# A change to a kernel

A Trainium2 kernel in raw Bass. Each change is traced through the code before it is run; then its result is given, and at the end why.

## The inputs

From the reference program:

~~~python
kernel_name = 'mk_perceiver_d1_seqx_r2_c3dde8'
~~~

The reference program's inputs, by name, type and shape:

~~~text
x: float32 [1, 512, 512]
ctx_768: float32 [1, 8192, 384]
L0_xattn_Wq: float32 [512, 512]
L0_xattn_bq: float32 [512]
L0_xattn_Wk: float32 [384, 512]
L0_xattn_bk: float32 [512]
L0_xattn_Wv: float32 [384, 512]
L0_xattn_bv: float32 [512]
L0_xattn_W1: float32 [512, 1024]
L0_xattn_b1: float32 [1024]
L0_xattn_W2: float32 [1024, 512]
L0_xattn_b2: float32 [512]
L0_attn_Wqkv: float32 [512, 1536]
L0_attn_Wout: float32 [512, 512]
L0_ffn_w_gate: float32 [1408, 512]
L0_ffn_w_up: float32 [1408, 512]
L0_ffn_w_down: float32 [512, 1408]
~~~

## The kernel

This version passes the check below. Parts that the changes do not touch are left out, as marked.

~~~python
from contextlib import ExitStack
import numpy as np
import concourse.bass as bass
from concourse import mybir
ALU = mybir.AluOpType
ACT = mybir.ActivationFunctionType
AX = mybir.AxisListType
F32 = mybir.dt.float32
F16 = mybir.dt.float16
BF16 = mybir.dt.bfloat16
U32 = mybir.dt.uint32
P = 128
T = 512
D = 512
TT = T // P
# ... lines 16 to 20 left out
HD = D // H
G = 4
# ... lines 23 to 31 left out
QB = 16
WSCALE = 256.0
PRODUCTS = ((0, 0), (0, 1), (1, 0))
SCALE = float(HD) ** -0.5
# ... lines 36 to 40 left out
S_BANKS = 3
# ... lines 42 to 47 left out
EARLY = (DK + 1) * 3 * D + DK * D + 2 * T + 3 * P
# ... lines 49 to 54 left out
        self.eng, self.sem, self.n, self.moving = eng, sem, 0, 0
# ... lines 56 to 61 left out
    def wait(self):
        self.eng.wait_ge(self.sem, self.n + self.moving)
# ... lines 64 to 66 left out
def wait(eng, sem, value):
    if not (isinstance(value, int) and value <= 0):
        eng.wait_ge(sem, value)
def constants():
    half = HD // 2
    theta = (1.0 / np.float32(10000.0) ** (np.arange(half, dtype=np.float32) / np.float32(half))).astype(np.float32)
    freqs = np.arange(T, dtype=np.float32)[None, :] * np.tile(theta, 2 * HG)[:, None]
    rot = np.zeros((P, P), np.float32)
    for h in range(HG):
        for d in range(half):
            rot[h * HD + d + half, h * HD + d] = -1.0
            rot[h * HD + d, h * HD + d + half] = 1.0
    q, k = np.arange(P)[:, None], np.arange(P)[None, :]
    return {
        "cos": np.cos(freqs).astype(np.float32),
        "sin": np.sin(freqs).astype(np.float32),
        "rot": rot,
# ... lines 84 to 88 left out
def perceiver(nc, a, out):
    with ExitStack() as whole:
# ... lines 91 to 96 left out
        k_dram = nc.dram_tensor("k_scratch", [H, 2 * HD, M], F16)
        v_dram = nc.dram_tensor("v_scratch", [H, P, M // P, HD], F32)
        o_dram = nc.dram_tensor("o_scratch", [H * HD, T], F32)
        wq_dram = [nc.dram_tensor(f"fp4_{n}", [2, P, INNER * D // P], F16) for n in ("gate", "up", "down")]
        sb = sb_in(whole)
        x = sb("x", [P, TT, D])
        ident = sb("ident", [P, P])
        identh = sb("identh", [P, P], F16)
# ... lines 105 to 128 left out
        def shifted(piece, chunk, *matrices):
# ... lines 130 to 132 left out
            for n, c in matrices:
                halves = room[:, at:at + n * c].bitcast(F16).rearrange("p (n s c) -> p n s c", n=n, s=2)
# ... lines 135 to 139 left out
        q_stack = piece([H, T], F16)
# ... lines 141 to 144 left out
        neg_max = piece([2, TT], F16)
# ... lines 146 to 148 left out
        xnT_q = piece([DK, T])
        qf = piece([G, T])
        b2 = piece([D])
        xattn = whole.enter_context(ExitStack())
        k_first = sb_in(xattn)("k_first", [P, M + CHK], F16)
# ... lines 154 to 158 left out
        pv_sum = piece([2, T])
        V_EARLY = M // P - 2 * BT
        sem = sem_in(xattn)
# ... lines 162 to 177 left out
        def layer_norm_vector(dve, chain, var_ready, sd_ready, k, xn, xn_ready, first=0, tiles=range(TT)):
# ... lines 179 to 192 left out
            for t in tiles:
                nc.vector.tensor_scalar(xn[:, t, :], x[:, t, :], mv[:, t, 0:1], r2[:, t:t + 1],
                                        ALU.subtract, ALU.mult).then_inc(xn_ready, 1)
# ... lines 196 to 204 left out
        with ExitStack() as st:
# ... lines 206 to 208 left out
            w_hi = sb("w_hi", [P, 2, CK, D], F16)
            w_lo = sb("w_lo", [P, 2, CK, D], F16)
            bq = sb("bq", [P, G])
            bk = sb("bk", [P, G])
            q_hi = sb("q_hi", [P, G, T], F16)
            q_lo = sb("q_lo", [P, G, T], F16)
            yT_hi = sb("yT_hi", [P, 2, CK, BLK], F16)
            yT_lo = sb("yT_lo", [P, 2, CK, BLK], F16)
            k_hi = sb("k_hi", [P, 2, G, BLK], F16)
            k_lo = sb("k_lo", [P, 2, G, BLK], F16)
# ... lines 219 to 228 left out
            w_out = sb("w_out", [P, 3, 2, UN], F16)
# ... lines 230 to 292 left out
            def _(sp):
# ... lines 294 to 308 left out
                def store_keys(i, u):
                    wait(sp, klo_ready, (2 * i + u + 1) * G)
                    wait(sp, khi_ready, (2 * i + u + 1) * G)
                    for at, half in enumerate((k_hi, k_lo, k_hi)):
                        sp.dma_start(k_first[at * HD:(at + 1) * HD, (2 * i + u) * BLK:(2 * i + u + 1) * BLK],
                                     half[0:HD, u, 0]).then_inc(k_out[u], 16)
# ... lines 315 to 407 left out
            def _(act):
                for w in range(2):
                    act.wait_ge(cross_in[w], 16)
                    nc.scalar.activation(w_hi[:, w], wkv[:, w], ACT.Copy, scale=WSCALE).then_inc(wsplit_hi, 1)
                    if w == 0:
                        act.wait_ge(yT_ready, 1)
                        nc.scalar.activation(yT_hi[:, 0], yT_ps[:], ACT.Copy).then_inc(yhi_ready, 1)
                act.wait_ge(bias_in, 32)
                def keys_out(i, u):
                    for g in range(G):
# ... lines 418 to 422 left out
                        nc.scalar.activation(kf[:, g % 2], k_ps[:, g % 2], ACT.Identity, bias=bk[:, g:g + 1],
                                             scale=1.0 / WSCALE).then_inc(kf_ready, 1)
                        nc.scalar.activation(k_hi[:, u, g], k_ps[:, g % 2], ACT.Identity, bias=bk[:, g:g + 1],
                                             scale=1.0 / WSCALE).then_inc(khi_ready, 1)
                def y_high(i, u):
                    wait(act, yT_ready, 2 * i + u + 2)
                    wait(act, v_ready, (2 * i + u) * BT)
                    nc.scalar.activation(yT_hi[:, 1 - u], yT_ps[:], ACT.Copy).then_inc(yhi_ready, 1)
                def values_out(i, u, tiles=range(BT)):
                    for t in tiles:
# ... lines 433 to 435 left out
                        nc.scalar.activation(v[:, u, :, t, :], v_ps[:, t % 2].rearrange("p (h d) -> p h d", d=HD),
                                             ACT.Copy, scale=1.0 / WSCALE).then_inc(vs_ready, 1)
# ... lines 438 to 445 left out
                for k in range(DK):
                    act.wait_ge(turned, k + 1)
                    nc.scalar.activation(xnT_q[:, k], v_ps[:, k % 2], ACT.Copy).then_inc(turned_out, 1)
# ... lines 449 to 463 left out
                nc.scalar.activation(q_stack[KROWS:KROWS + 1, 0, :], pre_ps[KROWS:KROWS + 1, :], ACT.Copy).then_inc(row_set, 1)
            @block.vector
            def _(dve):
                chain = Chain(dve, dve_chain)
                for w in range(2):
                    dve.wait_ge(wsplit_hi, w + 1)
                    nc.vector.scalar_tensor_tensor(out=w_lo[:, w].rearrange("p k n -> p (k n)"),
                                                   in0=wkv[:, w].rearrange("p k n -> p (k n)"), scalar=WSCALE,
                                                   in1=w_hi[:, w].rearrange("p k n -> p (k n)"),
                                                   op0=ALU.mult, op1=ALU.subtract).then_inc(wsplit_lo, 1)
                    if w == 0:
                        dve.wait_ge(yhi_ready, 1)
                        nc.vector.tensor_tensor(yT_lo[:, 0], yT_ps[:], yT_hi[:, 0], ALU.subtract).then_inc(ylo_ready, 1)
                dve.wait_ge(ident_in, 16)
                nc.vector.tensor_copy(identh[:], ident[:]).then_inc(const_ready, 1)
                def key_low(i, u, g):
# ... lines 480 to 482 left out
                    nc.vector.tensor_tensor(k_lo[:, u, g], kf[:, g % 2], k_hi[:, u, g], ALU.subtract).then_inc(klo_ready, 1)
                def y_low(i, u):
                    wait(dve, yhi_ready, 2 * i + u + 2)
                    nc.vector.tensor_tensor(yT_lo[:, 1 - u], yT_ps[:], yT_hi[:, 1 - u], ALU.subtract).then_inc(ylo_ready, 1)
# ... lines 487 to 502 left out
                def subtract(i, w):
                    wait(dve, wq_ready, 3 * i + w)
                    nc.vector.tensor_tensor(grid[:], qs[:], qr[:], ALU.subtract).then_inc(q_done, 1)
                def halves(i, w):
                    wait(dve, wq_ready, 3 * i + w + 1)
                    wait(dve, w_unit_out[w], 16 * i)
                    chain.link(nc.vector.tensor_scalar(w_out[:, w, 0], w_whole[:], WSCALE, None, ALU.mult))
                    nc.vector.scalar_tensor_tensor(out=w_out[:, w, 1], in0=w_whole[:], scalar=WSCALE, in1=w_out[:, w, 0],
                                                   op0=ALU.mult, op1=ALU.subtract).then_inc(halved, 1)
# ... lines 512 to 519 left out
                for w in range(3):
                    STEPS += [(scales, w)] + ([(halves, w - 1)] if w else []) + [(rounder, w), (add, w), (subtract, w)]
# ... lines 522 to 553 left out
                for g in range(G):
                    dve.wait_ge(qf_ready, g + 1)
                    dve.wait_ge(qhi_ready, g + 1)
                    nc.vector.tensor_tensor(q_lo[:, g], qf[:, g], q_hi[:, g], ALU.subtract).then_inc(qlo_ready, 1)
# ... lines 558 to 681 left out
        cos = piece([T])
        sin = piece([T])
        rot = piece([P])
# ... lines 685 to 689 left out
        with ExitStack() as st:
            stage = "attend_"
            sb, ps, sem = sb_in(st, stage), ps_in(st, stage), sem_in(st, stage)
            k_rest = sb("k_rest", [P, M - CHK], F16)
            prob = sb("prob", [P, PSLOTS, BT, T])
            vh_odd = sb("vh_odd", [P, M // P, HD])[:]
            vh = (vh_even, vh_odd)
            oT = sb("oT", [P, DK, T])
            oT_halves = sb("oT_halves", [P, 2, DK, T], F16)
            hT = sb("hT", [P, 2, T])
            hT_halves = k_first[:, 0:M].rearrange("p (s m t) -> p s m t", s=2, m=FM)
            piece = carve(early)
            piece([H, T], F16)
            sum_pool = piece([2, POOL_TILES * T])
            recip = sb("recip", [P, P])
            o_out = sb("o_out", [P, 2, P])
            banks = ps("banks", [P, S_BANKS + PRE_BANKS + 2, T])
            s_ps = banks[:, 0:S_BANKS]
# ... lines 708 to 773 left out
            def _(sp):
# ... lines 775 to 836 left out
                for dst, n in ((cos, "c_cos"), (sin, "c_sin"), (rot, "c_rot"), (mask, "c_mask")):
                    sp.dma_start(dst[:], a[n]).then_inc(const_in, 16)
            @block.tensor
            def _(pe):
# ... lines 841 to 865 left out
                def scores(i, s, q, t):
# ... lines 867 to 872 left out
                    for c in range(P // HD):
                        last = nc.tensor.matmul(s_ps[c * HD:(c + 1) * HD, s_bank[n], :], key_rows[:, c * HD:(c + 1) * HD],
# ... lines 875 to 898 left out
                def denominator(i, s):
# ... lines 900 to 906 left out
                    for n in range(tiles):
                        for t in range(TT):
                            last = nc.tensor.matmul(den_ps[t * HD:(t + 1) * HD, 0:P], ones[:],
                                                    sum_pool[:, s, n * T + t * P:n * T + (t + 1) * P],
# ... lines 911 to 1006 left out
            def _(act):
                def copy_row(h, bank):
                    act.wait_ge(row_ready, h + 1)
                    nc.scalar.activation(q_stack[KROWS:KROWS + 1, h, :], pre_ps[KROWS:KROWS + 1, bank, :],
                                         ACT.Copy).then_inc(row_set, 1)
                def read_pv(i, s):
# ... lines 1013 to 1015 left out
                    nc.scalar.activation(pv_sum[:, s], pv_ps[:], ACT.Copy).then_inc(pv_read, 1)
                O_HIGH_AT = (8, 10, 12)
                def head(i, s, first, last):
                    h = 2 * i + s
                    before = (i, 0) if s else (i - 1, 1)
                    for q in range(QUADS):
# ... lines 1022 to 1031 left out
                        for t in range(BT):
                            act.wait_ge(s_ready, BT * Q + t + 1)
                            nc.scalar.activation(prob[:, q % PSLOTS, t, :], s_ps[:, s_bank[BT * q + t]], ACT.Exp,
                                                 scale=SCALE).then_inc(p_ready, 1)
# ... lines 1036 to 1053 left out
                for m in range(FM):
                    act.wait_ge(h_ready, m + 1)
                    nc.scalar.activation(hT_halves[:, 0, m], banks[:, h_bank[m]], ACT.Relu, bias=b1[:, m:m + 1],
                                         scale=1.0 / WSCALE).then_inc(h_high, 1)
                    wait(act, h_low, m - 1)
                    nc.scalar.activation(hT[:, m % 2], banks[:, h_bank[m]], ACT.Relu, bias=b1[:, m:m + 1],
                                         scale=1.0 / WSCALE).then_inc(h_whole, 1)
            @block.vector
            def _(dve):
# ... lines 1063 to 1082 left out
                def split_weights(n):
# ... lines 1084 to 1088 left out
                    nc.vector.tensor_scalar(halves[:, 0], chunk, WSCALE, None, ALU.mult).then_inc(mlp_high, 1)
                    dve.wait_ge(mlp_high, n + 1)
                    nc.vector.scalar_tensor_tensor(out=halves[:, 1], in0=chunk, scalar=WSCALE, in1=halves[:, 0],
                                                   op0=ALU.mult, op1=ALU.subtract).then_inc(mlp_split, 1)
# ... lines 1093 to 1095 left out
                def sum_tiles(q):
                    sums = sum_pool[:, 1, 0:DVE_TILES * T].rearrange("p (n t) -> p n t", n=DVE_TILES)
# ... lines 1098 to 1107 left out
                def out_low(k):
                    dve.wait_ge(o_high, k + 1)
                    nc.vector.scalar_tensor_tensor(out=oT_halves[:, 1, k], in0=oT[:, k], scalar=bv[:, k:k + 1],
                                                   in1=oT_halves[:, 0, k], op0=ALU.add, op1=ALU.subtract).then_inc(o_low, 1)
                local_chunks = [(wqkv[:, k], wqkv_halves[:, k]) for k in range(DK)]
                def split_local(n):
# ... lines 1114 to 1117 left out
                    nc.vector.tensor_scalar(halves[:, 0], chunk, WSCALE, None, ALU.mult).then_inc(local_high, 1)
                    dve.wait_ge(local_high, n + 1)
                    nc.vector.scalar_tensor_tensor(out=halves[:, 1], in0=chunk, scalar=WSCALE, in1=halves[:, 0],
                                                   op0=ALU.mult, op1=ALU.subtract).then_inc(local_split, 1)
# ... lines 1122 to 1137 left out
                            if q < LAST_SUMMED:
                                sum_tiles(q)
                            if q in SPLIT_AT:
                                split_weights(SPLIT_AT.index(q))
                            if q in O_LOW_AT:
                                out_low(O_LOW_AT.index(q))
                head(0, 0, True, 2)
                head(0, 1, False, 2)
                for i in range(1, LASTPAIR):
                    head(i, 0, False, 2)
                    head(i, 1, False, 2)
                head(LASTPAIR, 0, False, 1)
                head(LASTPAIR, 1, False, 0)
                invert(LASTPAIR, 1)
                scale_out(LASTPAIR, 1, out_bank)
                split_weights(len(SPLIT_AT))
                out_low(DK - 1)
                for m in range(FM):
                    dve.wait_ge(h_whole, m + 1)
                    nc.vector.tensor_tensor(hT_halves[:, 1, m], hT[:, m % 2], hT_halves[:, 0, m], ALU.subtract).then_inc(h_low, 1)
                    if m == 0:
                        split_weights(len(SPLIT_AT) + 1)
                for t in range(TT):
                    split_local(t)
                    dve.wait_ge(y_ready, t + 1)
                    nc.vector.scalar_tensor_tensor(out=x[:, t], in0=banks[:, y_bank[t]], scalar=1.0 / WSCALE, in1=x[:, t],
                                                   op0=ALU.mult, op1=ALU.add).then_inc(y_added, 1)
                    if t < TT - 1:
                        dve.wait_ge(y_added, t + 1)
                        nc.vector.bn_stats(stats[:, t, :], x[:, t, :]).then_inc(stats_taken, 1)
                dve.wait_ge(y_added, TT)
                dve.wait_ge(stats_taken, TT - 1)
                dve.wait_ge(local_split, DK)
            @block.gpsimd
            def _(pool):
                def add_up(i, s, q):
                    Q = quad_no(i, s, q)
                    n = pool_tiles(q)
                    sums = sum_pool[:, s, 0:n * T].rearrange("p (n t) -> p n t", n=n)
                    if q:
                        pool.wait_ge(p_ready, BT * Q + n)
                    if q == 1:
                        wait(pool, den_ready, 2 * i + s - 1)
                        nc.gpsimd.tensor_tensor(sums, prob[:, 0, 0:n], prob[:, 1, 0:n],
                                                ALU.add).then_inc(pool_summed, 2)
                    elif q > 1:
                        pool.wait_ge(pool_summed, Q)
                        nc.gpsimd.tensor_tensor(sums, sums, prob[:, q % PSLOTS, 0:n],
                                                ALU.add).then_inc(pool_summed, 1)
                for s in range(2):
                    for q in range(QUADS):
                        add_up(0, s, q)
                for i in range(1, LASTPAIR):
                    for s in range(2):
                        for q in range(QUADS):
                            add_up(i, s, q)
                for q in range(QUADS):
                    add_up(LASTPAIR, 0, q)
        xattn.close()
        turned_area = sb_in(whole)("turned_area", [P, 2 * DK * INNER])
        piece = carve(turned_area)
        wT = [piece([2, DK, INNER], F16) for w in range(2)]
        wdT = carve(early)([2, IK, D], F16)
        wT_in = [sem_in(whole)(f"wT_in{w}") for w in range(3)]
        w_rows = [wq_dram[w][:].rearrange("s p (r c) -> s (p r) c", c=D) for w in range(2)]
        w_rows.append(wq_dram[2][:].rearrange("s p (r c) -> s (p r) c", c=INNER))
        piece = carve(late)
        xnT = piece([2, DK, T], F16)
        oT = piece([2, G, T], F16)
        first_xn = piece([D])
        first_n = piece([D])
        first_r = piece([D])
        first_xq = piece([D])
        first_max = piece([D // QB])
        first_scale = piece([D // QB])
        first_inv = piece([D // QB])
        first_ready = sem_in(whole)("first_ready")
        ROOT = 2.0 ** 63.5 * 0.98
        with ExitStack() as st:
            stage = "local_"
# ... lines 1218 to 1223 stand in the diff
            t_cos = piece([2, T])
            t_sin = piece([2, T])
            rotated = piece([2, T])
            r_hi = piece([2, G, T], F16)
            r_lo = piece([2, G, T], F16)
            kq_stack = sb("kq_stack", [P, 2, H, T], F16)
            v = sb("v_local", [P, TT, D])
            KW = 3 * P
            top = sb("top", [P, 2, 2 * D // P])
            total = sb("total", [P, 2, H])
            inv = sb("inv", [P, 2, H])
            pr = sb("pr", [P, 3, 2, D])
            prT = sb("prT", [P, 4, 2, D])
            s_ps = ps("sl_ps", [P, 2, 2, D])
            t_ps = ps("t_ps", [P, 2, D])
            o_ps = ps("ol_ps", [P, 2, D])
            consts = sem("consts")
            turned = sem("turned_l")
            turned_high = sem("turned_high")
            turned_out = sem("turned_out_l")
            qk_ready = sem("qk_ready")
            qk_out = sem("qk_out")
            rot_ready = sem("rot_ready")
            cos_done = sem("cos_done")
            roped = sem("roped")
            r_high = sem("r_high")
            r_low = sem("r_low")
            stacked = sem("stacked")
            v_ready = sem("v_ready_l")
            v_read = sem("v_read_l")
            s_ready = sem("s_ready_l")
            top_ready = sem("top_ready")
            p_ready = sem("p_ready_l")
            inv_ready = sem("inv_ready")
            p_scaled = sem("p_scaled")
            pT_ready = sem("pT_ready")
            pT_read = sem("pT_read")
            o_ready = sem("o_ready_l")
            o_high = sem("o_high_l")
            o_read = sem("o_read_l")
            y_ready = sem("y_ready_l")
            y_added = sem("y_added_l")
            dve_chain = sem("dve_chain_l")
            seen = [(max(0, t - WINDOW // P), min(t, WINDOW // P) + 1) for t in range(TT)]
            per_bank = [D // (nk * P) for _, nk in seen]
            units = [(t, h) for t in range(TT) for h in range(0, H, 2 * per_bank[t])]
            heads = [2 * per_bank[t] for t, _ in units]
            upto = [sum(heads[:n + 1]) for n in range(len(units))]
            groups_of = [[g for g in range(G) if h < (g + 1) * HG <= h + heads[n]] for n, (t, h) in enumerate(units)]
            closes = {n: t for n, (t, h) in enumerate(units) if h + heads[n] == H}
            def place(n, j):
                t, h = units[n]
                return j // per_bank[t], j % per_bank[t] * seen[t][1] * P
            def used(n):
                t = units[n][0]
                return per_bank[t] * seen[t][1] * P
            block = st.enter_context(nc.Block())
            @block.sync
            def _(sp):
                for kind in range(2):
                    sp.wait_ge(r_high, G * (kind + 1))
                    sp.wait_ge(r_low, G * (kind + 1))
                    for i in range(HG):
                        heads = kq_stack[:, kind].rearrange("p (g i) t -> p i g t", i=HG)
                        rows_i = slice(i * HD, (i + 1) * HD)
                        for at, half in enumerate((r_hi, r_lo, r_hi) if kind == 0 else (r_hi, r_hi, r_lo)):
                            sp.dma_start(heads[at * HD:(at + 1) * HD, i], half[rows_i, kind]).then_inc(stacked, 16)
                sp.wait_ge(stacked, 16 * 2 * 3 * HG)
                sp.wait_ge(v_ready, TT)
                for w, dst in enumerate(wT + [wdT]):
                    for half in range(2):
                        sp.dma_start(dst[:, half], w_rows[w][half], transpose=True).then_inc(wT_in[w], 16)
            @block.gpsimd
            def _(pool):
# ... lines 1298 to 1303 stand in the diff
                    nc.gpsimd.tensor_tensor(t_cos[:, m % 2], qk[:, m % 2], cos[:], ALU.mult).then_inc(cos_done, 1)
            @block.scalar
            def _(act):
                layer_norm_scalar(act, var_ready, sd_ready, 2)
                for k in range(DK):
                    act.wait_ge(turned, k + 1)
                    nc.scalar.activation(xnT[:, 0, k], s_ps[:, 1, k % 2], ACT.Copy).then_inc(turned_high, 1)
                def high(m):
                    act.wait_ge(roped, m + 1)
                    nc.scalar.activation(r_hi[:, m // G, m % G], rotated[:, m % 2], ACT.Copy,
                                         scale=(1.0, SCALE)[m // G]).then_inc(r_high, 1)
                for m in range(2 * G):
                    if m >= 2:
# ... lines 1317 to 1322 stand in the diff
                for t in range(TT):
                    act.wait_ge(v_ready, t + 1)
                    nc.scalar.activation(v[:, t], t_ps[:, t % 2], ACT.Copy, scale=1.0 / WSCALE).then_inc(v_read, 1)
                def turn_out(n):
                    t, h = units[n]
                    act.wait_ge(pT_ready, n + 1)
                    if n >= 4:
                        act.wait_ge(o_ready, sum(len(g) for g in groups_of[:n - 3]))
                    nc.scalar.activation(prT[:, n % 4, :, 0:used(n)], t_ps[:, :, 0:used(n)], ACT.Copy).then_inc(pT_read, 1)
                def exps(n):
                    t, h = units[n]
                    act.wait_ge(top_ready, n + 1)
                    wait(act, pT_ready, n - 2)
                    if h == 0 and t >= 2:
                        act.wait_ge(inv_ready, n - 1)
                    for j in range(heads[n]):
                        b, col = place(n, j)
                        w = seen[t][1] * P
                        nc.scalar.activation(pr[:, n % 3, b, col:col + w], s_ps[:, n % 2, b, col:col + w], ACT.Exp,
                                             bias=top[:, n % 2, j:j + 1],
                                             accum_out=total[:, t % 2, h + j:h + j + 1]).then_inc(p_ready, 1)
                for n in range(len(units) + 4):
                    if 2 <= n < len(units) + 2:
                        turn_out(n - 2)
                    if n < len(units):
                        exps(n)
                    if n - 4 in closes:
                        t = closes[n - 4]
                        act.wait_ge(o_ready, G * (t + 1))
                        nc.scalar.activation(oT[:, 0, :, t * P:(t + 1) * P], o_ps[:, t % 2].rearrange("p (g q) -> p g q", g=G),
                                             ACT.Copy).then_inc(o_high, 1)
            @block.vector
            def _(dve):
                chain = Chain(dve, dve_chain)
                layer_norm_vector(dve, chain, var_ready, sd_ready, 2, xn, xn_ready, first=TT - 1)
                for k in range(DK):
                    dve.wait_ge(turned, k + 1)
                    dve.wait_ge(turned_high, k + 1)
                    nc.vector.tensor_tensor(xnT[:, 1, k], s_ps[:, 1, k % 2], xnT[:, 0, k], ALU.subtract).then_inc(turned_out, 1)
                dve.wait_ge(const_in, 64)
                def low(m):
                    dve.wait_ge(r_high, m + 1)
# ... lines 1365 to 1371 stand in the diff
                    dve.wait_ge(cos_done, m + 1)
                    wait(dve, r_low, m - 1)
                    nc.vector.tensor_tensor(rotated[:, m % 2], t_cos[:, m % 2], t_sin[:, m % 2], ALU.add).then_inc(roped, 1)
                    if m >= 1:
                        low(m - 1)
                low(2 * G - 1)
                for k in range(DK):
                    wait(dve, local_split, DK + k)
                    nc.vector.tensor_scalar(wout_halves[:, k, 0], wout[:, k], WSCALE, None, ALU.mult).then_inc(local_high, 1)
                    dve.wait_ge(local_high, DK + k + 1)
                    nc.vector.scalar_tensor_tensor(out=wout_halves[:, k, 1], in0=wout[:, k], scalar=WSCALE,
                                                   in1=wout_halves[:, k, 0], op0=ALU.mult,
                                                   op1=ALU.subtract).then_inc(local_split, 1)
                def maxima(n):
                    t, h = units[n]
                    dve.wait_ge(s_ready, n + 1)
                    if n >= 2:
                        dve.wait_ge(p_ready, upto[n - 2])
                    nc.vector.tensor_reduce(top[:, n % 2, 0:heads[n]].rearrange("p (b j) -> p b j", b=2),
                                            s_ps[:, n % 2, :, 0:used(n)].rearrange("p b (j w) -> p b j w", j=per_bank[t]),
                                            AX.X, ALU.max, negate=True).then_inc(top_ready, 1)
                def normalise(n):
                    t, h = units[n]
                    dve.wait_ge(p_ready, upto[n])
                    if n >= 1:
                        dve.wait_ge(p_scaled, upto[n - 1])
                    nc.vector.reciprocal(inv[:, t % 2, h:h + heads[n]], total[:, t % 2, h:h + heads[n]]).then_inc(inv_ready, 1)
                    dve.wait_ge(inv_ready, n + 1)
                    for j in range(heads[n]):
                        b, col = place(n, j)
                        w = seen[t][1] * P
                        nc.vector.tensor_scalar(pr[:, n % 3, b, col:col + w], pr[:, n % 3, b, col:col + w],
                                                inv[:, t % 2, h + j:h + j + 1], None, ALU.mult).then_inc(p_scaled, 1)
                def out_low(t):
                    dve.wait_ge(o_high, t + 1)
                    tokens = slice(t * P, (t + 1) * P)
                    nc.vector.tensor_tensor(oT[:, 1, :, tokens], o_ps[:, t % 2].rearrange("p (g q) -> p g q", g=G),
                                            oT[:, 0, :, tokens], ALU.subtract).then_inc(o_read, 1)
                def add(t):
                    dve.wait_ge(y_ready, t + 1)
                    nc.vector.scalar_tensor_tensor(out=x[:, t], in0=o_ps[:, t % 2], scalar=1.0 / WSCALE, in1=x[:, t],
                                                   op0=ALU.mult, op1=ALU.add).then_inc(y_added, 1)
                    if 0 < t < TT - 1:
                        dve.wait_ge(y_added, t + 1)
                        chain(nc.vector.bn_stats(stats[:, t, :], x[:, t, :]))
                def first_tile():
                    def blocks(ap):
                        return ap.rearrange("p (b e) -> p b e", e=QB)
                    def each(scales):
                        return scales.unsqueeze(2).to_broadcast([P, D // QB, QB])
                    one = slice(0, 1)
                    dve.wait_ge(y_added, 1)
                    chain.link(nc.vector.bn_stats(stats[:, 0, :], x[:, 0, :]))
                    yield
                    chain.link(nc.vector.bn_aggr(mv[:, 0, :], stats[:, 0, :]))
                    chain.link(nc.vector.tensor_scalar(ve[:, one], mv[:, 0, 1:2], EPS, None, ALU.add))
                    yield
                    chain.link(nc.vector.tensor_scalar(r0[:, one].bitcast(U32), ve[:, one].bitcast(U32), 1, None,
                                                       ALU.logical_shift_right))
                    chain.link(nc.vector.tensor_scalar(r1[:, one], r0[:, one], ROOT, None, ALU.mult))
                    yield
                    chain.link(nc.vector.reciprocal(r2[:, one], r1[:, one]))
                    for _ in range(3):
                        yield
                        chain.link(nc.vector.tensor_tensor(r1[:, one], r2[:, one], r2[:, one], ALU.mult))
                        chain.link(nc.vector.tensor_tensor(r0[:, one], r1[:, one], ve[:, one], ALU.mult))
                        yield
                        chain.link(nc.vector.tensor_scalar(r1[:, one], r0[:, one], -0.5, 1.5, ALU.mult, ALU.add))
                        chain.link(nc.vector.tensor_tensor(r2[:, one], r2[:, one], r1[:, one], ALU.mult))
                    yield
                    chain.link(nc.vector.tensor_scalar(first_xn[:], x[:, 0, :], mv[:, 0, 0:1], r2[:, one], ALU.subtract,
                                                       ALU.mult))
                    yield
                    chain.link(nc.vector.tensor_reduce(first_max[:], blocks(first_xn[:]), AX.X, ALU.max,
                                                       apply_absolute_value=True))
                    yield
                    chain.link(nc.vector.tensor_scalar(first_scale[:], first_max[:], 1.0 / 6.0, 1e-12, ALU.mult, ALU.max))
                    chain.link(nc.vector.reciprocal(first_inv[:], first_scale[:]))
                    yield
                    chain.link(nc.vector.tensor_scalar(first_inv[:], first_inv[:], BELOW, None, ALU.mult))
                    chain.link(nc.vector.tensor_tensor(blocks(first_n[:]), blocks(first_xn[:]), each(first_inv[:]), ALU.mult))
                    yield
                    chain.link(nc.vector.tensor_scalar(first_r[:].bitcast(U32), first_n[:].bitcast(U32), EXPONENT, None,
                                                       ALU.bitwise_and))
                    yield
                    chain.link(nc.vector.tensor_scalar(first_r[:], first_r[:], 1.0, ROUND, ALU.max, ALU.mult))
                    yield
                    chain.link(nc.vector.tensor_tensor(first_n[:], first_n[:], first_r[:], ALU.add))
                    yield
                    chain.link(nc.vector.tensor_tensor(first_n[:], first_n[:], first_r[:], ALU.subtract))
                    yield
                    nc.vector.tensor_tensor(blocks(first_xq[:]), blocks(first_n[:]), each(first_scale[:]),
                                            ALU.mult).then_inc(first_ready, 1)
                preparing = None
                for n in range(len(units) + 6):
                    if n < len(units):
                        maxima(n)
                    if 1 <= n <= len(units):
                        normalise(n - 1)
                    if n - 4 in closes:
                        out_low(closes[n - 4])
                    if n - 6 in closes:
                        add(closes[n - 6])
                        if closes[n - 6] == 0:
                            preparing = first_tile()
                    elif preparing is not None:
                        next(preparing, None)
                for _ in preparing:
                    pass
                dve.wait_ge(first_ready, 1)
                dve.wait_ge(y_added, TT)
            @block.tensor
            def _(pe):
                keep_busy(t_ps[:, 0], 16)
                pe.wait_ge(xn_ready, 2 * TT)
                for k in range(DK):
                    wait(pe, turned_out, k - 1)
                    for t in range(TT):
                        last = nc.tensor.transpose(s_ps[:, 1, k % 2, t * P:(t + 1) * P], xn[:, t, k * P:(k + 1) * P],
                                                   ident[:])
                    last.then_inc(turned, 1)
# ... lines 1493 to 1503 stand in the diff
                            last = nc.tensor.matmul(s_ps[:, 0, m % 2], wqkv_halves[:, k, sw, cols], xnT[:, sx, k],
                                                    start=k == 0 and p == 0, stop=k == DK - 1 and p == 2)
                    last.then_inc(qk_ready, 1)
                    if m >= 1:
                        rotate(m - 1)
                rotate(2 * G - 1)
                for t in range(TT):
                    wait(pe, v_read, t - 1)
                    for k in range(DK):
                        for p, (sx, sw) in enumerate(PRODUCTS):
                            last = nc.tensor.matmul(t_ps[:, t % 2], xnT[:, sx, k, t * P:(t + 1) * P],
                                                    wqkv_halves[:, k, sw, 2 * D:3 * D],
                                                    start=k == 0 and p == 0, stop=k == DK - 1 and p == 2)
                    last.then_inc(v_ready, 1)
                keep_busy(o_ps[:, 0], 16)
# ... lines 1519 to 1525 stand in the diff
                    if n >= 2:
                        pe.wait_ge(p_ready, upto[n - 2])
                    for j in range(heads[n]):
                        b, col = place(n, j)
                        nc.tensor.matmul(s_ps[:, n % 2, b, col:col + nk * P], kq_stack[0:KROWS, 1, h + j, t * P:(t + 1) * P],
                                         kq_stack[0:KROWS, 0, h + j, k0 * P:(k0 + nk) * P], start=True, stop=False)
                        if t >= WINDOW // P:
                            nc.tensor.matmul(s_ps[:, n % 2, b, col:col + P], identb[:], maskb[:, P:2 * P], start=False,
                                             stop=False)
                        last = nc.tensor.matmul(s_ps[:, n % 2, b, col + (nk - 1) * P:col + nk * P], identb[:], maskb[:, 0:P],
                                                start=False, stop=True)
                    last.then_inc(s_ready, 1)
                def turn(n):
                    t, h = units[n]
                    pe.wait_ge(p_scaled, upto[n])
                    wait(pe, pT_read, n)
                    for b in range(2):
                        for col in range(0, used(n), P):
                            last = nc.tensor.transpose(t_ps[:, b, col:col + P], pr[:, n % 3, b, col:col + P], ident[:])
                    last.then_inc(pT_ready, 1)
                def values(n):
                    t, h = units[n]
                    k0, nk = seen[t]
                    pe.wait_ge(pT_read, n + 1)
                    wait(pe, y_added, t - 1)
                    for g in groups_of[n]:
                        for k in range(nk):
                            for i in range(HG):
                                head = g * HG + i
                                m = n - (h - head + heads[n] - 1) // heads[n]
                                b, col = place(m, head - units[m][1])
                                last = nc.tensor.matmul(o_ps[i * HD:(i + 1) * HD, t % 2, g * P:(g + 1) * P],
                                                        v[:, k0 + k, head * HD:(head + 1) * HD],
                                                        prT[:, m % 4, b, col + k * P:col + (k + 1) * P],
                                                        start=k == 0, stop=k == nk - 1)
                        last.then_inc(o_ready, 1)
                def back(t):
                    pe.wait_ge(o_read, t + 1)
                    if t == 0:
                        pe.wait_ge(local_split, 2 * DK)
                    for k in range(DK):
                        for p, (so, sw) in enumerate(PRODUCTS):
                            last = nc.tensor.matmul(o_ps[:, t % 2], oT[:, so, k, t * P:(t + 1) * P], wout_halves[:, k, sw],
                                                    start=k == 0 and p == 0, stop=k == DK - 1 and p == 2)
                    last.then_inc(y_ready, 1)
                for n in range(len(units) + 6):
                    if n < len(units):
                        local_scores(n)
                    if 0 <= n - 2 < len(units):
                        turn(n - 2)
                    if 0 <= n - 3 < len(units):
                        values(n - 3)
                    if n - 5 in closes:
                        back(closes[n - 5])
        with ExitStack() as st:
            stage = "ffn_"
            sb, ps, sem = sb_in(st, stage), ps_in(st, stage), sem_in(st, stage)
            xn = sb("xn_f", [P, D * TT])
            xq = sb("xq", [P, D * TT])
            xqT = sb("xqT", [P, 2, DK, T], F16)
            hT = sb("hqT", [P, 2, 2, IK, P], F16)
            whole_T = sb("whole_T", [P, 2, D])
            h = sb("h", [P, 512])
            x0_low = sem("x0_low")
            hq = sb("hq", [P, 2, INNER])
            gate = sb("gate", [P, 2, 512])
            NQ = 512
            amax = sb("amax_f", [P, NQ // QB])
            qscale = sb("qscale_f", [P, 2, NQ // QB])
            qinv = sb("qinv_f", [P, NQ // QB])
            qn = sb("qn_f", [P, 2, NQ])
            qr = sb("qr_f", [P, 2, NQ])
            w_ps = ps("w_ps", [P, 2, D])
            g_ps = ps("g_ps", [P, 2, D])
            u_ps = ps("u_ps", [P, 2, D])
            y_ps = ps("yf_ps", [P, 2, D])
            w_turned = sem("w_turned")
            w_out = sem("w_out_f")
            high_out = sem("high_out")
            low_out = sem("low_out")
# ... lines 1606 to 1631 left out
            STEP = 2.0 ** 22
# ... lines 1633 to 1642 left out
            def _(pool):
                for n, turn in enumerate(turns):
# ... lines 1645 to 1649 left out
                    nc.gpsimd.tensor_tensor(dst[1], like(dst[1], whole_T[:, n % 2, 0:width]), dst[0],
                                            ALU.subtract).then_inc(low_out, 1)
# ... lines 1652 to 1658 left out
            def _(act):
                def magnitude(*block):
# ... lines 1661 to 1663 left out
                    nc.scalar.activation(qr[:, n % 2, 0:width], qn[:, n % 2, 0:width], ACT.Abs,
                                         scale=STEP).then_inc(qr_ready, 1)
                def copy_out(*turn):
# ... lines 1667 to 1673 left out
                    nc.scalar.activation(dst[0], like(dst[0], w_ps[:, n % 2, 0:width]), ACT.Copy).then_inc(high_out, 1)
                    if n == 0:
                        return
                    nc.scalar.activation(whole_T[:, split % 2, 0:width], w_ps[:, n % 2, 0:width],
                                         ACT.Copy).then_inc(w_out, 1)
                def silu(t, c):
# ... lines 1680 to 1682 left out
                    nc.scalar.activation(gate[:, n % 2, 0:w], g_ps[:, n % 2, 0:w], ACT.Silu,
                                         scale=1.0 / WSCALE).then_inc(silu_ready, 1)
# ... lines 1685 to 1699 left out
            def _(dve):
# ... lines 1701 to 1705 left out
                def to_steps(k, src, n):
                    nb, scale = n // QB, qscale[:, k % 2, 0:n // QB]
                    chain.link(nc.vector.tensor_reduce(amax[:, 0:nb], blocks(src), AX.X, ALU.max, apply_absolute_value=True))
                    chain.link(nc.vector.tensor_scalar(scale, amax[:, 0:nb], 1.0 / 6.0, 1e-12, ALU.mult, ALU.max))
                    chain.link(nc.vector.reciprocal(qinv[:, 0:nb], scale))
# ... lines 1711 to 1713 left out
                def to_grid(k, dst, n, ready):
                    steps, value = qr[:, k % 2, 0:n], qn[:, k % 2, 0:n]
                    dve.wait_ge(qr_ready, k + 1)
                    chain.link(nc.vector.scalar_tensor_tensor(out=value, in0=steps, scalar=ROUND, in1=value, op0=ALU.max,
                                                              op1=ALU.subtract))
                    nc.vector.scalar_tensor_tensor(out=value, in0=steps, scalar=ROUND, in1=value, op0=ALU.max,
                                                   op1=ALU.subtract).then_inc(qr_read, 1)
# ... lines 1721 to 1725 left out
                nc.vector.tensor_tensor(high[1], like(high[1], w_ps[:, 0, 0:width]), high[0], ALU.subtract).then_inc(x0_low, 1)
                xn_t = xn[:].rearrange("p (t d) -> p t d", t=TT)
                layer_norm_vector(dve, chain, var_ready, sd_ready, 3, xn_t, xn_ready, first=TT - 1, tiles=range(1, TT))
                def first_part(*block):
# ... lines 1730 to 1737 left out
                    nc.vector.scalar_tensor_tensor(out=h[:, 0:width], in0=u_ps[:, n % 2, 0:width], scalar=1.0 / WSCALE,
# ... lines 1739 to 1751 left out
                def add_out(t):
                    dve.wait_ge(y_ready, t + 1)
                    nc.vector.scalar_tensor_tensor(out=x[:, t], in0=y_ps[:, t % 2], scalar=1.0 / WSCALE, in1=x[:, t],
# ... lines 1755 to 1829 left out
def kernel(**inputs):
# ... lines 1831 to 1842 left out
    out = nc.dram_tensor("out_0_dram", (1, T, D), _mybir.dt.float32, kind="ExternalOutput").ap()
# ... lines 1844 to 1846 left out
~~~

## The check

Each version is built for the chip and then run in the instruction-level simulator with its race detector on. The run must end, and the outputs must be finite and agree with the reference within bounds. A version can fail by a data race, a semaphore race, a deadlock, NaN or inf, wrong values, a read of memory that it has not written, or a refusal by the build. The simulator fills memory that was never written with NaN and refuses most reads of bytes that still belong to an earlier tile.

## Change 1, to the kernel above

~~~diff
--- before.py
+++ after.py
@@ -1218,6 +1218,10 @@
             sb, ps, sem = sb_in(st, stage), ps_in(st, stage), sem_in(st, stage)
             maskb = sb("maskb", [P, 2 * P], BF16)
             identb = sb("identb", [P, P], BF16)
+            roth = sb("roth", [P, P], F16)
+            qk_halves = sb("qk_halves", [P, 2, 2, T], F16)
+            qk_high = sem("qk_high")
+            qk_low = sem("qk_low")
             piece = carve(turned_area)
             xn = piece([TT, D])
             qk = piece([2, T])
@@ -1298,6 +1302,7 @@
                 pool.wait_ge(const_in, 64)
                 nc.gpsimd.tensor_copy(maskb[:], mask[:]).then_inc(consts, 1)
                 nc.gpsimd.tensor_copy(identb[:], ident[:]).then_inc(consts, 1)
+                nc.gpsimd.tensor_copy(roth[:], rot[:]).then_inc(consts, 1)
                 for m in range(2 * G):
                     pool.wait_ge(qk_out, m + 1)
                     wait(pool, roped, m - 1)
@@ -1317,6 +1322,9 @@
                         high(m - 2)
                     act.wait_ge(qk_ready, m + 1)
                     wait(act, roped, m - 1)
+                    wait(act, rot_ready, m - 1)
+                    nc.scalar.activation(qk_halves[:, m % 2, 0], s_ps[:, 0, m % 2], ACT.Copy,
+                                         scale=1.0 / WSCALE).then_inc(qk_high, 1)
                     nc.scalar.activation(qk[:, m % 2], s_ps[:, 0, m % 2], ACT.Copy, scale=1.0 / WSCALE).then_inc(qk_out, 1)
                 high(2 * G - 2)
                 high(2 * G - 1)
@@ -1365,7 +1373,15 @@
                     nc.vector.scalar_tensor_tensor(out=r_lo[:, m // G, m % G], in0=rotated[:, m % 2],
                                                    scalar=(1.0, SCALE)[m // G], in1=r_hi[:, m // G, m % G],
                                                    op0=ALU.mult, op1=ALU.subtract).then_inc(r_low, 1)
+                def qk_lower(m):
+                    dve.wait_ge(qk_high, m + 1)
+                    nc.vector.scalar_tensor_tensor(out=qk_halves[:, m % 2, 1], in0=s_ps[:, 0, m % 2], scalar=1.0 / WSCALE,
+                                                   in1=qk_halves[:, m % 2, 0], op0=ALU.mult, op1=ALU.subtract).then_inc(qk_low, 1)
+                qk_lower(0)
                 for m in range(2 * G):
+                    if m + 1 < 2 * G:
+                        wait(dve, rot_ready, m)
+                        qk_lower(m + 1)
                     dve.wait_ge(rot_ready, m + 1)
                     wait(dve, roped, m - 1)
                     chain.link(nc.vector.tensor_tensor(t_sin[:, m % 2], s_ps[:, 1, m % 2], sin[:], ALU.mult))
@@ -1493,11 +1509,17 @@
                 pe.wait_ge(turned_out, DK)
                 pe.wait_ge(const_in, 64)
                 def rotate(m):
-                    pe.wait_ge(qk_out, m + 1)
+                    pe.wait_ge(qk_low, m + 1)
+                    if m == 0:
+                        pe.wait_ge(consts, 3)
                     wait(pe, roped, m - 1)
-                    nc.tensor.matmul(s_ps[:, 1, m % 2], rot[:], qk[:, m % 2], start=True, stop=True).then_inc(rot_ready, 1)
+                    for half in range(2):
+                        last = nc.tensor.matmul(s_ps[:, 1, m % 2], roth[:], qk_halves[:, m % 2, half], start=half == 0,
+                                                stop=half == 1)
+                    last.then_inc(rot_ready, 1)
                 for m in range(2 * G):
                     wait(pe, qk_out, m - 1)
+                    wait(pe, qk_low, m - 1)
                     cols = slice((m + G) % (2 * G) * P, ((m + G) % (2 * G) + 1) * P)
                     for k in range(DK):
                         for p, (sx, sw) in enumerate(PRODUCTS):
@@ -1519,7 +1541,7 @@
                 pe.wait_ge(v_read, TT)
                 pe.wait_ge(roped, 2 * G)
                 pe.wait_ge(stacked, 16 * 2 * 3 * HG)
-                pe.wait_ge(consts, 2)
+                pe.wait_ge(consts, 3)
                 def local_scores(n):
                     t, h = units[n]
                     k0, nk = seen[t]
~~~

### Trace

1. The hunks in order.
 - Allocation: adds `roth` (F16, 256 bytes a partition), `qk_halves` `[P, 2, 2, T]` F16 (4096 bytes) and semaphores `qk_high`, `qk_low`.
 - Pool: a third `consts` increment, from the copy of `rot` to `roth`.
 - Scalar: waits on `rot_ready`, then writes `qk_halves[:, m % 2, 0]` from `s_ps[:, 0, m % 2]`; the old copy to `qk` follows.
 - Vector: `qk_lower(m)` writes `qk_halves[:, m % 2, 1]` from the same PSUM slice, one trip ahead.
 - Tensor: `rotate` uses two F16 matmuls and waits on `qk_low`; the projection also waits on `qk_low`.
 - Tensor: the later `consts` wait becomes 3.

2. Are the operands legal? Both operands of the new matmul are F16, and `rot` holds only -1, 0 and 1, exact in F16. The output `[P, 512]` fp32 fills one 2 KiB bank. `qk_lower` has one PSUM input, `in0`, and one SBUF input, so the limit of one PSUM tensor input is kept. The pool copy is SBUF to SBUF. The total SBUF space depends on left-out lines, so it cannot be formed; the growth is 4352 bytes.

3. Is `roth` written before its first read? Pool runs `pool.wait_ge(const_in, 64)` and then three copies, each adding one. `rotate(0)` has `pe.wait_ge(consts, 3)`, and 3 is reachable only when all three are complete. The later wait for 3 asks for nothing new. No wait on an intermediate value remains in the printed lines.

4. Can the four engines lock? First trip: PE projects m=0 with no positive waits, raising `qk_ready` to 1. Scalar writes the high half (`qk_high` 1) and `qk` (`qk_out` 1). Vector runs `qk_lower(0)`, making `qk_low` 1. PE projects m=1, giving `qk_ready` 2, then `rotate(0)` needs `qk_low` 1 and raises `rot_ready` to 1. Vector at m=0 runs `qk_lower(1)`, which needs `qk_high` 2; Scalar at m=1 needs `qk_ready` 2 only. Vector then takes `rot_ready` 1 and `cos_done` 1 and raises `roped` to 1.

5. A middle trip, m=4 on Vector: it waits `rot_ready` 4, from `rotate(3)` in PE trip 4. `qk_lower(5)` needs `qk_high` 6. Scalar trip 5 calls `high(3)`, needing `roped` 4 (Vector trip 3), then `qk_ready` 6, `roped` 4 and `rot_ready` 4. PE trip 5 needs `qk_out` 4 and `qk_low` 4; Vector has already reached `qk_low` 5. `rotate(4)` needs `qk_low` 5 and `roped` 3. `low(3)` on Vector needs `r_high` 4, which `high(3)` gives. All are met.

6. The last trip, m=7: the guard `if m + 1 < 2 * G` skips `qk_lower`, since `qk_lower(7)` ran at m=6. `rotate(7)` after the loop needs `qk_low` 8 and `roped` 6, both present, and gives `rot_ready` 8. The remaining `high(6)` and `high(7)` need `roped` 7 and 8. The cycle question closes without a deadlock.

7. Reuse of `qk_halves`: at m=2 Scalar overwrites slot 0, high half. Readers were `qk_lower(0)` and `rotate(0)`. `wait(act, rot_ready, m - 1)` asks for 1, and `rotate(0)` itself waited for `qk_low` 1, so both reads are finished. For the low half, `qk_lower(2)` runs at Vector m=1 after `wait(dve, rot_ready, m)` asks for 1. At m=7 the value is 6 for both, covering `rotate(5)`. These orders hold.

8. Reuse of `qk`: `rotate` no longer reads it, only Pool does. `wait(act, roped, m - 1)` covers Pool, because `roped` follows `cos_done`. The projection's overwrite of bank `s_ps[:, 0, m % 2]` waits `qk_out` m-1 and `qk_low` m-1, at m=2 both 1, covering both Scalar reads and the Vector read. PE against its readers is ordered.

9. Are the readers of that bank ordered among themselves? Scalar issues, with no wait between, the activation ending `.then_inc(qk_high, 1)` and then `nc.scalar.activation(qk[:, m % 2], s_ps[:, 0, m % 2], ...)`. Vector does `dve.wait_ge(qk_high, m + 1)` and reads `in0=s_ps[:, 0, m % 2]`. The wait covers only the first activation. At m=0 the increment releases Vector just as Scalar begins its second 512-column read of the same bank and all four quadrants. `qk_lower` has no wait on `qk_out`, and the second activation has no wait on `qk_low`.

10. Does something else separate them? At m=0 Vector has only to pass `const_in` before `qk_lower(0)`. At m=5 its extra wait is `rot_ready` 4, which Scalar has already waited for in trip 5. Nothing sets it after `qk_out`. The Trainium skill's PSUM page says that two engines on one bank and quadrant raise `PSUM_COLLISION`, Scalar read against Vector read included, with wrong data for the readers, and that hardware does not arbitrate.

11. Contrast within the same block: the `xnT` split has one Scalar read, then `turned_high`, then the Vector read, with no second Scalar read of that bank. The cross stage's second Scalar read of `k_ps` is paired with a Vector subtraction reading SBUF `kf`. The new pairing is a different one.

12. Do the values hold? High plus low F16 halves keep about 22 bits, and the fp32 accumulation uses `start=half == 0`. Within the projection's precision this is harmless, so F does not follow.

13. Weighing: waits, liveness, operands and writes are sound. The one open place is the concurrent read of `s_ps[:, 0, m % 2]` by Scalar and Vector after `qk_high`, a bank conflict from m=0 on. As both are reads, a checker looking only for writes would let it through, which is the main doubt. The forecast is a PSUM bank conflict, reported as a data race.

Verdict before the run: it fails with a data race (chance of passing: 42 in 100).

### Result

The version failed with a data race.

~~~text
PsumBankConflict: PSUM bank conflict (core 0): DVE READ(local_sl_ps) and the earlier Activation READ(local_sl_ps) both use PSUM bank 0, partitions 0-31, and nothing orders them: the earlier instruction is Activation instruction #1307 and engine DVE is only synchronized with Activation instructions through #1306.
Prior Instruction I-23575 : ACT Activation out=[dt.float32@turned_area_set+2048:[[11264, 128], [1, 512]]] in=[dt.float32@local_sl_ps_set:[[2048, 128], [1, 512]], 0, 0.00390625, 0] func=ActivationFunctionType.Copy  update:S[local_qk_out]++1
Current Instruction I-23850 : DVE TensorScalarPtr wait:S[local_qk_high]>=1 out=[dt.float16@local_qk_halves_set+512:[[2048, 128], [1, 512]]] in=[dt.float32@local_sl_ps_set:[[2048, 128], [1, 512]], 0.00390625, dt.float16@local_qk_halves_set:[[2048, 128], [1, 512]]] op0=AluOpType.mult reverse0=False op1=AluOpType.subtract reverse1=False apply_transpose=False is_tensor_scalar_addr=False is_scalar_tensor_tensor=True is_tensor_tensor_scan=False negate_second_output=False  update:S[local_qk_low]++1
~~~

## Trying a fix

Step 9 found this. Activation #1307 is the `qk` copy updating `local_qk_out`; DVE's `qk_lower(0)` waits only for `local_qk_high` 1, given by #1306, and both read bank 0 of `local_sl_ps`. Repair: `qk_lower` must also wait for `qk_out` at `m + 1`.

~~~diff
--- before.py
+++ after.py
@@ -1376,4 +1376,5 @@
                 def qk_lower(m):
                     dve.wait_ge(qk_high, m + 1)
+                    dve.wait_ge(qk_out, m + 1)
                     nc.vector.scalar_tensor_tensor(out=qk_halves[:, m % 2, 1], in0=s_ps[:, 0, m % 2], scalar=1.0 / WSCALE,
                                                    in1=qk_halves[:, m % 2, 0], op0=ALU.mult, op1=ALU.subtract).then_inc(qk_low, 1)
~~~

With `qk_out` at `m + 1`, both Scalar reads of the bank are complete before Vector reads it; Scalar's next use follows `qk_ready`, whose projection waited for `qk_low`. Scalar has no wait between its two copies, so the added wait closes no cycle. No space or count changes. The doubt left is a second fault that the first one hid, such as the bounds on the values. Chance of passing: 88 in 100.

The patched version passed the check.

The run confirms that waiting for `qk_out` at `m + 1` removes the conflict and brings neither a deadlock nor a second fault; the patched version was not run on a chip. This cures the fault. It gives up only the overlap of `qk_lower(m)` with Scalar's copy to `qk`, which is the conflict itself. The `qk_high` wait kept beside it is now redundant, since `qk_out` follows it on Scalar. The printed code shows no other place to mend.

## Why change 1 failed

The PSUM page of the Trainium skill gives the deciding rule: two engines on one bank and quadrant must be ordered, reads against reads included.

Before the change Scalar was the only reader of these projection results, and the projection waited on `qk_out` before it wrote the bank again.

A chip would be harmed where the reads overlap, mostly through wrong data in the reads. This kernel on a chip: not run.

The trace in hindsight. Steps 9 and 10 decided it, and both hold: the increment that releases Vector comes before Scalar's second read, and nothing else separates the two.

The doubt in step 13, that a checker might look only for writes, is settled: both accesses in the message are READ.

The pass of the patched version agrees with the liveness findings of steps 4 to 6. Step 2 left the SBUF total open because of left-out lines; that pass shows that the buffers fit.

To carry over. When a change lets two engines access one PSUM bank and quadrant, check that each access by one is ordered against each access by the other, by a wait on either side, because even read against read is a conflict there. A wait on the first of two reads leaves the second unordered.
